# A change to a kernel

A Trainium2 kernel in Tile. Each change is traced through the code before it is run; then its result is given, and at the end why.

## The inputs

From the reference program:

~~~python
kernel_name = 'mk_adj_resnorm_d4_adj_64_1e2c82'
~~~

The reference program's inputs, by name, type and shape:

~~~text
x: float32 [16, 1024, 64]
adj: float32 [16, 1024, 1024]
nodemask: bool [16, 1024]
L0_gnn_W1: float32 [64, 128]
L0_gnn_b1: float32 [128]
L0_gnn_W2: float32 [128, 64]
L0_gnn_b2: float32 [64]
L1_gnn_W: float32 [3, 64, 64]
L1_gnn_b: float32 [3, 64]
L1_gnn_gamma: float32 [3, 64]
L1_gnn_beta: float32 [3, 64]
L2_gnn_W_neighbors: float32 [64, 64]
L2_gnn_W_self: float32 [64, 64]
L2_gnn_bias: float32 [1, 64]
~~~

## The kernel

This version passes the check below. Parts that the changes do not touch are left out, as marked.

~~~python
import itertools
from contextlib import ExitStack
import concourse.bass as bass
import concourse.tile as tile
from concourse import mybir
from concourse.bass import ds, ts
from concourse.masks import make_identity
from concourse._compat import with_exitstack
F32 = mybir.dt.float32
F16 = mybir.dt.float16
BF16 = mybir.dt.bfloat16
U8 = mybir.dt.uint8
U16 = mybir.dt.uint16
I32 = mybir.dt.int32
AF = mybir.ActivationFunctionType
ALU = mybir.AluOpType
AX = mybir.AxisListType
P = 128
T_THRESH = 10.0
MAGIC = 1.5 * 2.0**23
EPS = 1e-5
BIG = 2.0**60
TURN = 2
S = 6
NB, F = 64, 16
KC = 4
G8 = 8
@with_exitstack
def gnn_stack(
# ... lines 30 to 49 left out
):
    nc = tc.nc
    B, N, C = x.shape
    H = W1.shape[1]
    L = gW.shape[0]
    T = N // P
    HALF = N // 2
    V = nc.vector
    const = ctx.enter_context(tc.tile_pool(name="const", bufs=1))
    graph = ctx.enter_context(tc.tile_pool(name="graph", bufs=1))
    sorts = ctx.enter_context(tc.tile_pool(name="sorts", bufs=2))
    dil = ctx.enter_context(tc.tile_pool(name="dil", bufs=1))
    big = ctx.enter_context(tc.tile_pool(name="big", bufs=2))
    prod = ctx.enter_context(tc.tile_pool(name="prod", bufs=2))
    wts = ctx.enter_context(tc.tile_pool(name="wts", bufs=6))
    work = ctx.enter_context(tc.tile_pool(name="work", bufs=2))
    lay = ctx.enter_context(tc.tile_pool(name="lay", bufs=1))
    strm = ctx.enter_context(tc.tile_pool(name="strm", bufs=3))
    small = ctx.enter_context(tc.tile_pool(name="small", bufs=2))
    dram = ctx.enter_context(tc.tile_pool(name="dram", bufs=2, space=bass.MemoryType.DRAM))
    dram1 = ctx.enter_context(tc.tile_pool(name="dram1", bufs=1, space=bass.MemoryType.DRAM))
    ps_x = ctx.enter_context(tc.tile_pool(name="ps_x", bufs=3, space=bass.MemoryType.PSUM))
    ps_e = ctx.enter_context(tc.tile_pool(name="ps_e", bufs=3, space=bass.MemoryType.PSUM))
    ps_f = ctx.enter_context(tc.tile_pool(name="ps_f", bufs=1, space=bass.MemoryType.PSUM))
    ps_l = ctx.enter_context(tc.tile_pool(name="ps_l", bufs=1, space=bass.MemoryType.PSUM))
    def bank(pool, name, dt=F32):
        return pool.tile([P, 512 if dt == F32 else 1024], dt, tag="b", name=name)
    ident = const.tile([P, P], F32, name="ident")
    make_identity(nc, ident)
    ident16 = const.tile([P, P], F16, name="ident16")
    V.tensor_copy(ident16, ident)
    offdiag = const.tile([P, P], F16, name="offdiag")
    V.tensor_scalar(offdiag, ident, -1.0, 1.0, ALU.mult, ALU.add)
    one16 = const.tile([P, 2], F16, name="one16")
    V.memset(one16, 1.0)
    by_s = const.tile([P, 4, S], F32, name="by_s")
# ... lines 86 to 89 left out
    prows = []
    for i in range(2):
        t = const.tile([P, N], F16, name=f"prow{i}")
        nc.gpsimd.memset(t, 0.0)
        prows.append(t)
    mask8 = const.tile([P, B, T], U8, name="mask8")
    nc.sync.dma_start(out=mask8, in_=maskT)
    steps_in = [dram1.tile([TURN, P, C // 2, 2, 2, F], F16, name=f"steps{i}") for i in range(2)]
    rows_in = [dram1.tile([5, C, N], F16, name=f"rows{i}") for i in range(2 * TURN)]
    nosync = mybir.DependencyInfo(mybir.DependencyClass.NoSync, mybir.DependencyReason.DATA)
    before = {}
    def link(engine, ins):
        ins = getattr(ins, "ins", ins)
        if engine in before:
            tc.add_manual_dep(ins, before[engine].name, nosync, reason="in order")
        before[engine] = ins
    def transpose(out, in_, id_):
        link("PE", nc.tensor.transpose(out, in_, id_))
    def matmul(*args, **kw):
        link("PE", nc.tensor.matmul(*args, **kw))
# ... lines 110 to 113 left out
        def __init__(self, engine, name):
            self.engine, self.name = engine, name
        def __getattr__(self, op):
            call = getattr(self.engine, op)
            def do(*args, **kw):
                ins = call(*args, **kw)
                if Ordered.on:
                    link(self.name, ins)
                    if self.name == "DVE":
                        self.count(op, args[0])
                return ins
            return do
        def count(self, op, out):
            n = 1
            for d in out.shape[1:]:
                n *= d
            half = out.dtype in (F16, BF16)
            ns = dict(tensor_tensor_scan=2.1, scalar_tensor_tensor=1.05).get(op)
            if ns is None:
                ns = 0.53 if half else 1.05
                if op == "tensor_scalar":
                    ns /= 2
            Ordered.through = max(Ordered.through, Ordered.now) + 150 + ns * n
    V, A = Ordered(nc.vector, "DVE"), Ordered(nc.scalar, "ACT")
    waiting = []
    def later(*calls):
        item = list(calls)
        waiting.append(item)
        return item
    def finish(item):
        while item:
            item.pop(0)()
    def some_later():
        for item in waiting:
            if item:
                item.pop(0)()
        waiting[:] = [item for item in waiting if item]
    PE, PEV, PEN, PENV, HOLD, KEEP = "p", "pv", "pn", "pnv", "ph", "h"
    def pairs(a, k, j):
        v = a.rearrange("p (b s) -> p b s", s=2 * k)
        if j == k:
            return v[:, :, 0:k].unsqueeze(2), v[:, :, k : 2 * k].unsqueeze(2)
        v = v[:, :, j : 2 * k - j].rearrange("p b (g c s) -> p b g c s", c=2, s=j)
        return v[:, :, :, 0], v[:, :, :, 1]
    def ends(a, k, j):
        (ps, pn), (es, _) = a.ap
        return bass.AP(
            a.tensor, a.offset,
            [[ps, pn], [2 * k * es, N // (2 * k)], [(2 * k - j) * es, 2], [es, j]],
        )
    def kept_of(a, k, j):
        n = HALF if j == k else HALF // k * (k - j)
        return a[:, 0:n], a[:, 0:n].rearrange("p (b g s) -> p b g s", b=N // (2 * k), s=j)
    def slot(name):
        t = sorts.tile([P, 2 * N], F16, tag="s", name=name)
        return t.bitcast(F32), t[:, 0:N], t[:, N : 2 * N]
    def steps():
        k = 1
        while k < N:
            j = k
            while j:
                yield k, j
                j //= 2
            k *= 2
    swaps = [
        dram1.tile([P, HALF], F16, name=f"swaps{i}") for i, _ in enumerate(steps())
    ]
    def ranks_of(rows, alone):
        def extra(name):
            if not alone:
                return slot(name)
            t = strm.tile([P, N], F32, tag="a", name=name)
            h = t.bitcast(F16)
            return t, h[:, 0:N], h[:, N : 2 * N]
        ii = extra("ii")[0].bitcast(I32)
        nc.gpsimd.iota(ii, pattern=[[1, N]], base=0, channel_multiplier=0)
        _, r, d = slot("sr")
        V.tensor_copy(r, ii)
        spare = d
        for (k, j), kept in zip(reversed(list(steps())), reversed(swaps)):
            m = sorts.tile([P, HALF], F16, tag="m", name="m", bufs=2)
# ... lines 195 to 199 left out
            def kept_part(df=df, mf=mf):
                V.tensor_tensor(df, df, mf, ALU.mult)
            def both_sides(lo=lo, hi=hi, dv=dv):
                V.tensor_tensor(lo, lo, dv, ALU.add)
                V.tensor_tensor(hi, hi, dv, ALU.subtract)
            rest = later(kept_part, both_sides)
            yield
            finish(rest)
        def keep(y, a):
            for u in range(TURN):
                nc.sync.dma_start(out=rows[u][y], in_=a[u * C : (u + 1) * C, :])
        _, bj, f = extra("sb")
        V.tensor_scalar(bj, r, 1.0 / F, 1536.0 - 15.0 / 32.0, ALU.mult, ALU.add)
        V.tensor_scalar(bj, bj, -1536.0, None, ALU.add)
        keep(0, bj)
        V.tensor_scalar(f, bj, -float(F), None, ALU.mult)
        V.tensor_tensor(f, f, r, ALU.add)
        yield
        for y, cond, top in ((1, ALU.is_lt, 13.0), (3, ALU.is_ge, 23.0)):
            e, t = r, spare
            V.tensor_scalar(t, f, 10.0, 1024.0, cond, ALU.mult)
            V.tensor_scalar(e, f, -1.0, top, ALU.mult, ALU.add)
            V.tensor_tensor(e.bitcast(U16), e, t, ALU.mult)
            keep(y, e)
            if y == 1:
                V.tensor_tensor(t, e, bj, ALU.mult)
                keep(2, t)
            yield
    def sort_pair(b, rows, found, alone=False):
        v, _, _ = slot("sv")
        for u in range(TURN):
            for c2 in range(2):
                q0 = (u * 2 + c2) * (C // 2)
                nc.sync.dma_start(
# ... lines 234 to 236 left out
        for (k, j), kept in zip(steps(), swaps):
            v2, _, _ = slot("sv")
            m = sorts.tile([P, HALF], F16, tag="m", name="m", bufs=2)
# ... lines 240 to 256 left out
        t = small.tile([P, 6], F32, tag="span", name="span")
        bits = small.tile([P, 3], I32, tag="bits", name="bits")
# ... lines 259 to 269 left out
        scaled, _, _ = slot("sv")
# ... lines 271 to 273 left out
        back = dram.tile([P, 2], F32, name="back")
# ... lines 275 to 282 left out
        down, _, _ = slot("sv")
        V.tensor_copy(down[:, 0:F], scaled[:, 0:F])
        V.tensor_tensor(down[:, F:N], scaled[:, F:N], scaled[:, 0 : N - F], ALU.subtract)
        step, _, _ = slot("sv")
        V.tensor_tensor(step[:, 0 : N - 1], down[:, 0 : N - 1], down[:, 1:N], ALU.subtract)
        firsts, lasts = (a.rearrange("p (b f) -> p b f", f=F) for a in (down, step))
        V.tensor_scalar(lasts[:, :, F - 1 : F], firsts[:, :, 0:1], -1.0, None, ALU.mult)
        yield
        both = sorts.tile([P, 2 * N], F16, tag="s", name="sv")
# ... lines 292 to 304 left out
        if not alone:
            yield "4"
            yield from ranks_of(rows, False)
    def load_rows(rows, gr):
        for k in range(KC):
            nc.sync.dma_start(
                out=prows[gr % 2][32 * k : 32 * k + 10],
                in_=rows.rearrange("y (c q) n -> q y c n", c=2)[KC * gr + k],
            )
    def dilate(g, found):
        mk = small.tile([P, T], F32, tag="mk", name="mk")
        V.tensor_copy(mk, mask8[:, g, :])
        den = small.tile([P, 2, T], F32, tag="den", name="den", bufs=3)
        vt = graph.tile([P, T, N], F16, tag="vt", name="vt", bufs=2)
        def block_of(t):
            a = []
            for h in range(2):
                a.append(strm.tile([P, HALF], F32, tag="da", name="da", bufs=2))
                nc.sync.dma_start(out=a[h], in_=adj[g, ts(t, P), ts(h, HALF)])
            return a
        a = block_of(0)
        yield
        for t in range(T):
            sc = dil.tile([P, 2 * N], F16, tag="d", name="sc")
# ... lines 329 to 341 left out
            sk = small.tile([P, 5], F32, tag="sk", name="sk")
            G = nc.gpsimd
# ... lines 344 to 356 left out
            def edges(q=q, nb=nb):
                V.tensor_tensor(q, q, nb, ALU.mult)
            def own(q=q[:, ts(t, P)]):
                V.scalar_tensor_tensor(q, ident16, 0.25, q, ALU.mult, ALU.add)
            rest = later(edges, own)
# ... lines 362 to 384 left out
        rd = dram.tile([S, N], F16, name="rd")
        wd = dram.tile([S, N], F16, name="wd", bufs=3)
# ... lines 387 to 394 left out
        def wide_of(i):
            return by_s[:, i].unsqueeze(1).to_broadcast([P, T, S])
        pos = small.tile([P, T, S], F32, tag="pos", name="pos", bufs=1)
        nb1 = small.tile([P, T], F32, tag="nb1", name="nb1", bufs=1)
        rw = small.tile([P, T, 2 * S], F16, tag="rw", name="rw", bufs=1)
# ... lines 400 to 412 left out
        sc = dil.tile([P, 2 * N], F16, tag="d", name="sc")
# ... lines 414 to 416 left out
        found.append((vt, rd, wd, den))
    def mm(out, lhsT, rhs, start, stop, group=None):
        kw = {}
        if group is not None:
            kw = dict(tile_position=(0, 32 * group))
        matmul(out, lhsT=lhsT, rhs=rhs, start=start, stop=stop, skip_group_check=True, **kw)
    def quarters(a):
        return [(k, a[32 * k : 32 * k + 32]) for k in range(KC)]
    def word_part(gr, xw, k, part, alone=False):
        xi, t = part // 2, part % 2 * 4
        pa = bank(ps_x, "pa")
        for i in range(4):
            mm(
                pa[:, ts(i, P)], prows[gr % 2][:, ts(t + i, P)],
                words_by[:, k, xi * P : xi * P + P], True, True,
            )
        half = xw[:, xi, t : t + 4].rearrange("p t m -> p (t m)")
        if xi:
            A.activation(half, pa, AF.Abs)
        elif alone:
            V.tensor_scalar(half, pa, 0.0, 1.0, ALU.max, ALU.min)
        else:
            A.activation(half, pa, AF.Relu, bias=1.0, scale=-1.0)
    def word_end(xw, xi):
        whole = xw[:, xi].rearrange("p t m -> p (t m)")
        A.activation(whole, whole, AF.Relu, bias=1.0, scale=-1.0)
    def counts(vt, words, h, cc, dw):
        hs = ts(h, HALF)
        for k in range(KC):
            xw = words[k]
            x1 = bank(ps_x, "x1")
            for j in range(T):
                mm(x1, xw[:, 0, j], vt[:, j, hs], j == 0, j == T - 1)
                if j == T - 1:
                    A.activation(cc[:, k], x1, AF.Copy, bias=1024.0)
                yield
            x2 = bank(ps_x, "x2")
            for j in range(T):
                mm(x2, xw[:, 1, j], vt[:, j, hs], j == 0, j == T - 1)
                if j == T - 1:
                    A.activation(dw[:, 1, k], x2, AF.Copy)
                yield
                if j == 5:
                    mm(x1, neg16, cc[:, k], False, True)
                    A.activation(dw[:, 0, k], x1, AF.Copy, bias=1024.0)
                    yield
    class Unit:
        def __init__(self, gi, gr, h):
            self.gi, self.gr, self.h, self.hs = gi, gr, h, ts(h, HALF)
            self.mt, self.pr, self.q, self.pv, self.val = {}, {}, {}, {}, {}
            self.cc = big.tile([P, KC, HALF], F16, tag="cc", name="cc")
            self.dw = big.tile([P, 2, KC, HALF], F16, tag="dw", name="dw")
        def masks(self, s):
            mt = big.tile([P, KC, HALF], F16, tag="mt", name="mt", bufs=5)
            r = self.gi["rB"][s][:, self.hs]
            V.tensor_tensor(
                mt, self.cc, r.unsqueeze(1).to_broadcast([P, KC, HALF]), ALU.is_le
            )
            self.mt[s] = mt
        def products(self, s):
            mt = self.mt[s]
            pr = prod.tile([P, 2, KC * HALF], F16, tag="p", name="pr")
            V.tensor_tensor(
                pr,
                mt.rearrange("p k n -> p (k n)").unsqueeze(1).to_broadcast([P, 2, KC * HALF]),
                self.dw.rearrange("p a k n -> p a (k n)"), ALU.mult,
            )
            self.pr[s] = pr
        def words(self, s):
            pw, pr = bank(ps_e, "pw"), self.pr.pop(s)
            for k, o in quarters(pw):
                mm(o, subr[:, s, 32 * k : 32 * k + 32], rcs[self.gi["g"] % 2][:, self.hs], True, False, k)
            for a in range(2):
                for k, o in quarters(pw):
                    mm(o, red[:, a], pr[:, a, ts(k, HALF)], False, a == 1, k)
            q = work.tile([P, HALF], F16, tag="qq", name="qq")
            A.activation(q, pw, AF.Copy)
            self.q[s] = q
        def ranks(self, s):
            pv, q = bank(ps_e, "pv"), self.q.pop(s)
            for k, o in quarters(pv):
                mm(o, lead[:, 32 * k : 32 * k + 32], q, True, True, k)
            A.activation(pv, pv, AF.Relu, bias=thr, scale=BIG)
            self.pv[s] = pv
        def steps(self, s):
            pv, mt = self.pv.pop(s), self.mt.pop(s)
            for i in range(2):
                for k, o in quarters(pv):
                    mm(o, self.gi["txw"][:, KC * self.gr + k, i], mt[:, k], False, i == 1, k)
            val = work.tile([P, HALF], F32, tag="val", name="val", bufs=6)
            A.activation(val, pv, AF.Relu, scale=-1.0)
            return val
    def row_of(i):
        return 32 * (i % 4) + 8 * (i // 4)
    class Sums:
        def __init__(self, gi, gr):
            self.gi, self.gr, self.val = gi, gr, []
        def add(self, i):
            if i == 0:
                self.fc = bank(ps_f, "fc")
            f0 = 24 - 8 * i
            for j, val in enumerate(self.val):
                mm(self.fc[32 * j : 32 * j + 32], fin[:, f0 : f0 + 32], val, i == 0, i == 2, j)
            self.val = []
        def store(self):
            v = work.tile([P, HALF], F32, tag="sv", name="v", bufs=1)
            A.copy(v, self.fc)
            nc.sync.dma_start(out=self.gi["aggd"][self.gr], in_=v)
    def wide(name, tag=None, bufs=1):
        return lay.tile([P, HALF], F32, tag=tag or name, name=name, bufs=bufs)
    last_graph = []
    def stay_warm(n):
        for _ in range(n if last_graph else 0):
            matmul(
                bank(ps_x, "warm"), lhsT=ident16, rhs=rcs[0][:, 0:HALF], start=True, stop=True
            )
    def normalized(yT, name):
        yield PE
        pc = bank(ps_l, "pc")
        for t in range(T // 2):
            matmul(
                pc[:, ts(t, P)], lhsT=yT[:, ts(t, P)], rhs=center, start=True, stop=True
            )
        sq = wide("sq", tag="hw")
        A.activation(sq, pc, AF.Square)
        stay_warm(16)
        yield KEEP
        var = small.tile([P, T], F32, tag="var", name="var")
        V.tensor_reduce(var, sq.rearrange("p (t c) -> p t c", c=C), axis=AX.X, op=ALU.add)
        V.tensor_scalar(var, var, 1.0 / C, EPS, ALU.mult, ALU.add)
        rstd = small.tile([P, T], F32, tag="rstd", name="rstd")
        nc.gpsimd.tensor_tensor(rstd, var, neghalf, ALU.pow)
        yield KEEP
        dst = wide(name, tag="node")
        V.tensor_tensor(
            dst.rearrange("p (t c) -> p t c", c=C), pc.rearrange("p (t c) -> p t c", c=C),
            rstd.unsqueeze(2).to_broadcast([P, T, C]), ALU.mult,
        )
        return dst
    def turned(src):
        pt = bank(ps_l, "pt")
        for t in range(T // 2):
            transpose(pt[:, ts(t, P)], src[:, ts(t, P)], ident)
        return pt
    def block(src, j):
        o = (j % (T // 2)) * P + (j // (T // 2)) * C
        return src[:, o : o + C]
    def along(lhs, source, tiles=()):
        tiles = list(tiles)
        def fetch(n):
            for j in range(len(tiles), min(len(tiles) + n, T)):
                tiles.append(strm.tile([P, N], F32, tag="a", name="a"))
                nc.sync.dma_start(out=tiles[j], in_=source(j))
# ... lines 570 to 585 left out
    def flat(a):
        return a.rearrange("p h c -> p (h c)")
    def halves_in(dst, src):
        for h in range(2):
            nc.sync.dma_start(out=dst[h * C : (h + 1) * C], in_=src(h))
    def degrees(g, deg):
        def half_of(i):
            ac = strm.tile([P, HALF], F32, tag="ac", name="ac", bufs=1)
            j, h = divmod(i, 2)
            nc.sync.dma_start(out=ac, in_=adjT[g, ts(j, P), ts(h, HALF)])
            return ac
# ... lines 597 to 603 left out
    def held(g):
        tiles = []
        for i in range(6):
            t = wts.tile([P, 2, T, P], F16, tag="xw", name="xw").rearrange("p x t m -> p (x t m)")
            tiles.append(t.bitcast(F32))
        for i in range(2):
            t = big.tile([P, KC, HALF], F16, tag="cc", name="cc").rearrange("p k n -> p (k n)")
            tiles.append(t.bitcast(F32))
        for i in range(2):
            t = big.tile([P, 2, KC, HALF], F16, tag="dw", name="dw")
            t = t.rearrange("p a k n -> p (a k n)").bitcast(F32)
            tiles += [t[:, 0:N], t[:, N : 2 * N]]
        for i in range(2):
            t = prod.tile([P, 2, KC * HALF], F16, tag="p", name="pr")
# ... lines 618 to 624 left out
    def layers(g, aggd, wd, least, den, deg, rows=(), columns=()):
# ... lines 626 to 633 left out
        inv = dram.tile([2, N], F32, name="inv")
        x0 = wide("x0", tag="xa")
        halves_in(x0, lambda h: xT[g, :, ts(h, HALF)])
        mt = small.tile([P, HALF], U8, tag="mt", name="mt", bufs=1)
# ... lines 638 to 646 left out
        for i in range(S // 2):
            a = strm.tile([P, N], F32, tag="a", name="v").rearrange("p (s n) -> p s n", s=2)
# ... lines 649 to 654 left out
        byt = small.tile([3 * T, P], F32, tag="byt", name="byt", bufs=1)
# ... lines 656 to 681 left out
        py = bank(ps_l, "py")
# ... lines 683 to 692 left out
        x1 = wide("x1", tag="xa")
# ... lines 694 to 716 left out
        x2 = yield from normalized(y, "x2")
# ... lines 718 to 737 left out
        pa = yield from along(x3, lambda j: adjT[g, ts(j, P), :], columns)
# ... lines 739 to 749 left out
    def rows_of(g):
        return rows_in[g % (2 * TURN)]
    def sort_of(i, found, alone=False):
        rows = [rows_of(i * TURN + u) for u in range(TURN)]
        return sort_pair(i * TURN, rows, found, alone)
    def all_of(gen):
        for _ in gen:
            pass
    PLACE, BUSY, LATE = 2900, 4500, 4
    class Spread:
# ... lines 760 to 762 left out
        def __init__(self, gen, steps, first, end, wait=LATE):
            self.gen, self.steps, self.first, self.end, self.done = gen, steps, first, end, 0
            self.wait = wait
            self.next, self.held = "", 0
        def step(self, place):
            kind = self.next
            if "p" in kind:
# ... lines 770 to 780 left out
            if "v" in kind or ("h" in kind and "h" not in self.next):
                Spread.closed = place + 1
        def ready(self, place):
            if "h" in self.next:
                return place >= self.held + (2 if "p" in self.next else 1)
            if self.next[:1].isdigit() and place < self.held + int(self.next[0]):
                return False
            late = self.late(place)
            if late < 0 or (late < self.wait and Ordered.through - Ordered.now > BUSY):
                return False
            return "p" not in self.next or (
# ... lines 792 to 794 left out
            )
        def at(self, place):
            last = place + 1 >= self.end
            while self.gen is not None and (last or self.ready(place)):
                if "p" in self.next:
                    if Spread.taken and not last:
                        return
                    while Spread.owner not in (None, self):
                        Spread.owner.step(place)
                self.step(place)
        def late(self, place):
            if "h" in self.next:
                return self.end
            return place + 1 - self.first - (self.done + 1) * (self.end - self.first) / self.steps
    ROWS = 146
    SLOTS, n_sort = 2 * G8 * S, len(swaps)
    sorted_, parts, infos = [], [], {}
    def info(g):
        vt, rd, wd, den = parts.pop()
        infos[g] = dict(g=g, vt=vt, rd=rd, wd=wd, den=den, rB={})
        xs, back = sorted_[g // TURN]
        u = g % TURN
        least = small.tile([P, 2], F32, tag="least", name="least", bufs=3)
        for h in range(2):
            nc.sync.dma_start(out=least[h * C : (h + 1) * C], in_=back[u * C : (u + 1) * C])
        txw = graph.tile([P, C // 2, 2, 2, F], F16, tag="txw", name="txw", bufs=2)
        nc.sync.dma_start(
            out=txw.rearrange("p q i c f -> p (q i c f)"),
            in_=xs[u].rearrange("p q i c f -> p (q i c f)"),
        )
        nc.sync.dma_start(out=rcs[g % 2][0:S], in_=rd)
        infos[g].update(least=least, txw=txw)
    def units():
        for g in range(B):
            for gr in range(G8):
                for h in range(2):
                    yield g, gr, h
    all_units = list(units())
    n_units = len(all_units)
    def load_rank(g, s):
        r = graph.tile([P, N], F16, tag=f"rB{s}", name="rB")
        nc.sync.dma_start(out=r, in_=infos[g]["rd"][s].partition_broadcast(P))
        infos[g]["rB"][s] = r
    sorting, dilating = sort_of(0, sorted_, True), dilate(0, parts)
    Ordered.on = True
    for i, what in enumerate(sorting):
        if i == 0:
            onerow = strm.tile([P, N], F32, tag="a", name="onerow").bitcast(F16)[0:C, 0:N]
            nc.gpsimd.memset(onerow, 1.0)
            for r in rows_in:
                nc.sync.dma_start(out=r[4], in_=onerow)
            nothing = strm.tile([P, N], F32, tag="a", name="nothing").bitcast(F16)
            nc.gpsimd.memset(nothing, 0.0)
            for r in steps_in:
                for u in range(TURN):
# ... lines 850 to 856 left out
    all_of(dilating)
    Ordered.on, Ordered.through = False, 0
    neg16 = const.tile([P, P], F16, name="neg16")
    V.tensor_scalar(neg16, ident, -1.0, None, ALU.mult)
    ones = const.tile([P, P], F32, name="ones")
    nc.gpsimd.memset(ones, 1.0)
    neghalf = const.tile([P, T], F32, name="neghalf")
    nc.gpsimd.memset(neghalf, -0.5)
    icol = const.tile([P, 8], I32, name="icol")
    col = const.tile([P, 32], F32, name="col")
    def column(i):
        return col[:, i : i + 1]
    nc.gpsimd.iota(icol[:, 0:1], pattern=[[0, 1]], base=0, channel_multiplier=1)
# ... lines 870 to 872 left out
    PCOL, PHALF, PBLK = column(0), column(1), column(2)
    PODD, PF = column(3), column(4)
    V.scalar_tensor_tensor(PODD, PHALF, -2.0, PCOL, ALU.mult, ALU.add)
    V.scalar_tensor_tensor(PF, PBLK, -16.0, PCOL, ALU.mult, ALU.add)
    PEVEN = column(5)
    V.tensor_scalar(PEVEN, PODD, -1.0, 1.0, ALU.mult, ALU.add)
    def iota16(t, pattern):
        i = strm.tile([P, N], I32, tag="a", name="ioti")
        nc.gpsimd.iota(i[:, 0:P], pattern=pattern, base=0, channel_multiplier=0)
        V.tensor_copy(t, i[:, 0:P])
        return t
    setup = strm.tile([P, N], F32, tag="a", name="setup").bitcast(F16)
    iota_bb = iota16(setup[:, 0:P], [[1, NB], [0, 2]]).rearrange("p (b c) -> p b c", c=2)
    iota_f = iota16(setup[:, P : 2 * P], [[0, P // F], [1, F]])
    iota_c = iota16(setup[:, 2 * P : 3 * P], [[1, P // F], [0, F]])
    iota_w = iota16(setup[:, 3 * P : 4 * P], [[1, P]])
    lead = const.tile([P, P], F16, name="lead")
    sgn = column(7)
    V.tensor_scalar(sgn, PF, 9.0, 2.0, ALU.is_equal, ALU.mult)
    V.tensor_scalar(sgn, sgn, -1.0, None, ALU.add)
    lt = setup[:, 4 * P : 5 * P]
# ... lines 894 to 905 left out
    red = const.tile([P, 2, 32], F16, name="red")
# ... lines 907 to 911 left out
    subr = const.tile([P, S, P], F16, name="subr")
    fin = const.tile([P, 56], F32, name="fin")
# ... lines 914 to 939 left out
    qparts = const.tile([P, 3], F32, name="qparts")
# ... lines 941 to 943 left out
    by_row = strm.tile([P, N], F32, tag="a", name="by_row")[:, 0 : S * P]
# ... lines 945 to 954 left out
    rcs = []
    for i in range(2):
        t = const.tile([P, N], F16, name=f"ranks{i}")
# ... lines 958 to 961 left out
    scales = const.tile([P, 32], F32, name="scales")
# ... lines 963 to 967 left out
    base16 = const.tile([P, 1], F16, name="base16")
# ... lines 969 to 975 left out
    words_of = setup[:, 5 * P : 7 * P].rearrange("p (x b c) -> p x b c", x=2, c=2)
    pi = column(26)
    V.scalar_tensor_tensor(pi, column(8), -32.0, PCOL, ALU.mult, ALU.add)
    pw_ = const.tile([P, 8], F32, name="pw_")
    for y in range(5):
        V.tensor_scalar(pw_[:, 6:7], pi, 2.0 * y, None, ALU.is_equal)
        V.tensor_scalar(
            pw_[:, y : y + 1], pi, 2.0 * y + 1.0, pw_[:, 6:7], ALU.is_equal, ALU.add
        )
    slope, level = column(27), column(28)
    V.scalar_tensor_tensor(slope, pw_[:, 1:2], -2.0, pw_[:, 4:5], ALU.mult, ALU.add)
    V.scalar_tensor_tensor(level, pw_[:, 2:3], 2.0, pw_[:, 1:2], ALU.mult, ALU.add)
    V.tensor_tensor(level, level, pw_[:, 0:1], ALU.subtract)
    V.tensor_scalar(words_of[:, 0], iota_bb, slope, level, ALU.mult, ALU.add)
    V.tensor_scalar(slope, pw_[:, 4:5], -1.0, None, ALU.mult)
    V.tensor_tensor(level, pw_[:, 0:1], pw_[:, 4:5], ALU.add)
    V.tensor_tensor(level, level, pw_[:, 3:4], ALU.subtract)
    V.tensor_scalar(words_of[:, 1], iota_bb, slope, level, ALU.mult, ALU.add)
    for c2, mine in enumerate((PEVEN, PODD)):
        V.tensor_scalar(words_of[:, :, :, c2], words_of[:, :, :, c2], mine, None, ALU.mult)
    words_by = const.tile([P, KC, 2 * P], F16, name="words_by")
    nc.gpsimd.memset(words_by, 0.0)
    for k in range(KC):
        r = slice(32 * k, 32 * k + 32)
        V.tensor_copy(words_by[r, k], words_of[r].rearrange("p x b c -> p (x b c)"))
    load_rows(rows_of(0), 0)
    load_rows(rows_of(0), 1)
    words = {0: {}}
    for k in range(KC):
        words[0][k] = wts.tile([P, 2, T, P], F16, tag="xw", name="xw")
        for part in range(4):
            word_part(0, words[0][k], k, part, True)
        word_end(words[0][k], 1)
    all_of(sorting)
    info(0)
    for s in range(S):
        load_rank(0, s)
    def words_at(place):
        nq, at = divmod(place + 6, 4 * S)
        nq += 1
        k, j = divmod(at, 6)
        if nq >= B * G8:
            return
        if j == 0:
            words.setdefault(nq, {})[k] = wts.tile([P, 2, T, P], F16, tag="xw", name="xw")
        xi, j = divmod(j, 3)
        if j < 2:
            word_part(nq, words[nq][k], k, 2 * xi + j)
        else:
            word_end(words[nq][k], xi)
    live = {}
    def unit_of(u):
        g, gr, h = all_units[u]
        live[u] = Unit(infos[g], gr, h)
        return live[u], counts(infos[g]["vt"], words[g * G8 + gr], h, live[u].cc, live[u].dw)
    _, counting = unit_of(0)
    all_of(counting)
    live[0].masks(0)
    w1 = const.tile([P, 2, H], F32, name="w1")
    gw = const.tile([P, L, 2, C], F32, name="gw")
    wn = const.tile([P, 2, C], F32, name="wn")
    ws = const.tile([P, 2, C], F32, name="ws")
# ... lines 1038 to 1045 left out
    w2 = const.tile([H, C], F32, name="w2")
    nc.sync.dma_start(out=w2, in_=W2)
    vcol = const.tile([P, 3 + 3 * L], F32, name="vcol")
# ... lines 1049 to 1057 left out
    def vec(i):
        return vcol[:, i : i + 1]
    center = const.tile([P, P], F32, name="center")
# ... lines 1061 to 1064 left out
    for place in range(-6, 0):
        words_at(place)
    _, counting = unit_of(1)
    all_of(itertools.islice(counting, 68 // S))
    pairs_of, background, resident = {}, [], ()
    for y in range(n_units * S + S + 2):
        Ordered.on = y < n_units * S
        u, i = divmod(y, S)
        g, z = divmod(y, SLOTS)
        running = u < n_units
        if running and z == 0:
            infos[g]["aggd"] = dram.tile([G8, P, HALF], F32, name="aggd")
            deg = small.tile([P, 3, T], F32, tag="deg", name="deg")
            base = 2 * SLOTS * g
            if g == 0 and TURN < B:
                background.append(
                    Spread(sort_of(1, sorted_), 2 * n_sort + 12, 0, base + 2 * SLOTS + ROWS)
                )
            if g + 1 < B:
                background.append(Spread(dilate(g + 1, parts), 64, base, base + 168))
            background.append(
                Spread(degrees(g, deg), 2 * T + 2, base, base + 184)
# ... lines 1087 to 1107 left out
        q, p = divmod(y, 2 * S)
        nq = q + 1
        if running and p == 2 and nq + 1 < B * G8:
            load_rows(rows_of((nq + 1) // G8), (nq + 1) % G8)
        nu, sixth = divmod(y + 1, S)
        nu += 1
        if sixth == 0 and nu < n_units:
            _, counting = unit_of(nu)
        v, s = divmod(y + 1, S)
        if v < n_units:
            live[v].masks(s)
            some_later()
        v, s = divmod(y, S)
# ... lines 1121 to 1123 left out
        for half in range(2):
            if running:
# ... lines 1126 to 1128 left out
                if g % TURN and place == base + ROWS and g + 3 < B:
                    background.append(
                        Spread(
                            sort_of((g + 3) // TURN, sorted_), 2 * n_sort + 12, place,
                            place + 4 * SLOTS,
                        )
                    )
# ... lines 1136 to 1140 left out
            if running:
                words_at(2 * y + half)
            if nu < n_units:
                n = 2 * sixth + half
                all_of(itertools.islice(counting, 68 * (n + 1) // 12 - 68 * n // 12))
        if nu < n_units and sixth == S - 1:
            all_of(counting)
        if z >= SLOTS - S + 2 and g + 1 < B:
            load_rank(g + 1, z - (SLOTS - S + 2))
        if z < 2 and 0 < g < B:
            load_rank(g, S - 2 + z)
        if z == 1 and g == B:
# ... lines 1153 to 1161 left out
def program(shapes):
# ... lines 1163 to 1167 left out
    for name, (shape, dtype) in shapes.items():
        kind = "ExternalOutput" if name == "out" else "ExternalInput"
        dt = mybir.dt.from_np(dtype)
        args.append(nc.dram_tensor(f"{name}_dram", shape, dt, kind=kind).ap())
# ... lines 1172 to 1177 left out
    b, n, _ = x.shape
# ... lines 1179 to 1192 left out
def kernel(**inputs):
    from concourse.bass_utils import run_bass_kernel_spmd
    given = arrays_of(inputs)
    shapes = {name: (a.shape, a.dtype) for name, a in given.items()}
    shapes["out"] = shapes["x"]
    nc = program(shapes)
    r = run_bass_kernel_spmd(nc, [{f"{k}_dram": a for k, a in given.items()}], core_ids=[0])
    return r.results[0]["out_dram"]
~~~

## The check

Each version is built for the chip and then run in the instruction-level simulator with its race detector on. The run must end, and the outputs must be finite and agree with the reference within bounds. A version can fail by a data race, a semaphore race, a deadlock, NaN or inf, wrong values, a read of memory that it has not written, or a refusal by the build. The simulator fills memory that was never written with NaN and refuses most reads of bytes that still belong to an earlier tile. Tile gives a tile its slot at its first write; tiles of one tag take their slots in the order in which the code first writes them, while other ready work may be reordered; a deadlock over slots is found when the kernel is built.

## Change 1, to the kernel above

~~~diff
--- before.py
+++ after.py
@@ -1,4 +1,3 @@
-import itertools
 from contextlib import ExitStack
 import concourse.bass as bass
 import concourse.tile as tile
@@ -20,6 +19,10 @@
 MAGIC = 1.5 * 2.0**23
 EPS = 1e-5
 BIG = 2.0**60
+UNIT = 16.0 + 2.0**-3
+FULL = 8192.0
+COUNTED = 1024.0 + (FULL - 8.0) / UNIT
+HIGH = 16.0 + 2.0**-6
 TURN = 2
 S = 6
 NB, F = 64, 16
@@ -74,6 +77,10 @@
     ps_l = ctx.enter_context(tc.tile_pool(name="ps_l", bufs=1, space=bass.MemoryType.PSUM))
     def bank(pool, name, dt=F32):
         return pool.tile([P, 512 if dt == F32 else 1024], dt, tag="b", name=name)
+    def sums_bank(name):
+        return ps_x.tile([P, 512], F32, tag="x", name=name, bufs=2)
+    def side_bank(name):
+        return ps_x.tile([P, 512], F32, tag="y", name=name, bufs=1)
     ident = const.tile([P, P], F32, name="ident")
     make_identity(nc, ident)
     ident16 = const.tile([P, P], F16, name="ident16")
@@ -95,7 +102,7 @@
     mask8 = const.tile([P, B, T], U8, name="mask8")
     nc.sync.dma_start(out=mask8, in_=maskT)
     steps_in = [dram1.tile([TURN, P, C // 2, 2, 2, F], F16, name=f"steps{i}") for i in range(2)]
-    rows_in = [dram1.tile([5, C, N], F16, name=f"rows{i}") for i in range(2 * TURN)]
+    rows_in = [dram1.tile([3, C, N], F16, name=f"rows{i}") for i in range(2 * TURN)]
     nosync = mybir.DependencyInfo(mybir.DependencyClass.NoSync, mybir.DependencyReason.DATA)
     before = {}
     def link(engine, ins):
@@ -215,16 +222,12 @@
         V.tensor_scalar(f, bj, -float(F), None, ALU.mult)
         V.tensor_tensor(f, f, r, ALU.add)
         yield
-        for y, cond, top in ((1, ALU.is_lt, 13.0), (3, ALU.is_ge, 23.0)):
-            e, t = r, spare
-            V.tensor_scalar(t, f, 10.0, 1024.0, cond, ALU.mult)
-            V.tensor_scalar(e, f, -1.0, top, ALU.mult, ALU.add)
-            V.tensor_tensor(e.bitcast(U16), e, t, ALU.mult)
-            keep(y, e)
-            if y == 1:
-                V.tensor_tensor(t, e, bj, ALU.mult)
-                keep(2, t)
-            yield
+        e, t = r, spare
+        V.tensor_scalar(t, f, 15.0, 1024.0, ALU.is_lt, ALU.mult)
+        V.tensor_scalar(e, f, -1.0, 18.0, ALU.mult, ALU.add)
+        V.tensor_tensor(e.bitcast(U16), e, t, ALU.mult)
+        keep(1, e)
+        yield
     def sort_pair(b, rows, found, alone=False):
         v, _, _ = slot("sv")
         for u in range(TURN):
@@ -308,7 +311,7 @@
     def load_rows(rows, gr):
         for k in range(KC):
             nc.sync.dma_start(
-                out=prows[gr % 2][32 * k : 32 * k + 10],
+                out=prows[gr % 2][32 * k : 32 * k + 6],
                 in_=rows.rearrange("y (c q) n -> q y c n", c=2)[KC * gr + k],
             )
     def dilate(g, found):
@@ -423,43 +426,54 @@
     def quarters(a):
         return [(k, a[32 * k : 32 * k + 32]) for k in range(KC)]
     def word_part(gr, xw, k, part, alone=False):
-        xi, t = part // 2, part % 2 * 4
-        pa = bank(ps_x, "pa")
+        t = part * 4
+        pa = side_bank("pa")
         for i in range(4):
-            mm(
-                pa[:, ts(i, P)], prows[gr % 2][:, ts(t + i, P)],
-                words_by[:, k, xi * P : xi * P + P], True, True,
-            )
-        half = xw[:, xi, t : t + 4].rearrange("p t m -> p (t m)")
-        if xi:
-            A.activation(half, pa, AF.Abs)
-        elif alone:
-            V.tensor_scalar(half, pa, 0.0, 1.0, ALU.max, ALU.min)
+            mm(pa[:, ts(i, P)], prows[gr % 2][:, ts(t + i, P)], words_by[:, k], True, True)
+        half = xw[:, t : t + 4].rearrange("p t m -> p (t m)")
+        if alone:
+            V.tensor_scalar(half, pa, 0.0, UNIT, ALU.max, ALU.min)
         else:
-            A.activation(half, pa, AF.Relu, bias=1.0, scale=-1.0)
-    def word_end(xw, xi):
-        whole = xw[:, xi].rearrange("p t m -> p (t m)")
-        A.activation(whole, whole, AF.Relu, bias=1.0, scale=-1.0)
-    def counts(vt, words, h, cc, dw):
-        hs = ts(h, HALF)
+            A.activation(pa, pa, AF.Relu, bias=UNITS, scale=-1.0)
+            A.activation(half, pa, AF.Relu, bias=UNITS, scale=-1.0)
+    chain = []
+    def parts_of(x, unit, k):
+        tmp = {}
+        def bins():
+            mm(x, uncount, unit.cc[:, k], False, True)
+            tmp["h"] = work.tile([P, HALF], F16, tag="h16", name="h16", bufs=2)
+            A.activation(tmp["h"], x, AF.Copy, bias=HIGH - 2.0**-7 + 2.0**-12)
+        def high():
+            mm(x, neg16, tmp["h"], False, True)
+            tmp["l"] = work.tile([P, HALF], F16, tag="l16", name="l16", bufs=2)
+            A.activation(tmp["l"], x, AF.Copy, bias=32.0 * HIGH, scale=32.0)
+            y0 = side_bank("y0")
+            mm(y0, diff_h, tmp["h"], True, True)
+            A.activation(unit.dw[:, 0, k], y0, AF.Identity, bias=FIRST)
+        def low():
+            y1 = side_bank("y1")
+            mm(y1, diff_c, unit.cc[:, k], True, False)
+            mm(y1, diff_l, tmp["l"], False, True)
+            A.activation(unit.dw[:, 1, k], y1, AF.Copy)
+        return bins, high, low
+    def counts(unit, words):
+        vt, rc = unit.gi["vt"], rcs[unit.gi["g"] % 2]
         for k in range(KC):
-            xw = words[k]
-            x1 = bank(ps_x, "x1")
-            for j in range(T):
-                mm(x1, xw[:, 0, j], vt[:, j, hs], j == 0, j == T - 1)
-                if j == T - 1:
-                    A.activation(cc[:, k], x1, AF.Copy, bias=1024.0)
+            x = sums_bank("x")
+            for phase in range(3):
+                for n in range(3 * phase, 3 * phase + 3):
+                    if n == 0:
+                        mm(x, offset, rc[:, unit.hs], True, False)
+                    else:
+                        mm(x, words[k][:, n - 1], vt[:, n - 1, unit.hs], False, n == T)
+                if phase == 2:
+                    A.activation(
+                        unit.cc[:, k], x, AF.Copy, bias=COUNTED, scale=1.0 / UNIT
+                    )
+                if chain:
+                    chain.pop(0)()
                 yield
-            x2 = bank(ps_x, "x2")
-            for j in range(T):
-                mm(x2, xw[:, 1, j], vt[:, j, hs], j == 0, j == T - 1)
-                if j == T - 1:
-                    A.activation(dw[:, 1, k], x2, AF.Copy)
-                yield
-                if j == 5:
-                    mm(x1, neg16, cc[:, k], False, True)
-                    A.activation(dw[:, 0, k], x1, AF.Copy, bias=1024.0)
-                    yield
+            chain.extend(parts_of(x, unit, k))
     class Unit:
         def __init__(self, gi, gr, h):
             self.gi, self.gr, self.h, self.hs = gi, gr, h, ts(h, HALF)
@@ -528,7 +542,7 @@
     def stay_warm(n):
         for _ in range(n if last_graph else 0):
             matmul(
-                bank(ps_x, "warm"), lhsT=ident16, rhs=rcs[0][:, 0:HALF], start=True, stop=True
+                side_bank("warm"), lhsT=ident16, rhs=rcs[0][:, 0:HALF], start=True, stop=True
             )
     def normalized(yT, name):
         yield PE
@@ -842,7 +856,7 @@
             onerow = strm.tile([P, N], F32, tag="a", name="onerow").bitcast(F16)[0:C, 0:N]
             nc.gpsimd.memset(onerow, 1.0)
             for r in rows_in:
-                nc.sync.dma_start(out=r[4], in_=onerow)
+                nc.sync.dma_start(out=r[2], in_=onerow)
             nothing = strm.tile([P, N], F32, tag="a", name="nothing").bitcast(F16)
             nc.gpsimd.memset(nothing, 0.0)
             for r in steps_in:
@@ -858,6 +872,17 @@
     Ordered.on, Ordered.through = False, 0
     neg16 = const.tile([P, P], F16, name="neg16")
     V.tensor_scalar(neg16, ident, -1.0, None, ALU.mult)
+    diff_l = const.tile([P, P], F16, name="diff_l")
+    V.tensor_copy(diff_l[:, 0:2], ident[:, 0:2])
+    V.tensor_tensor(diff_l[:, 2:P], ident[:, 2:P], ident[:, 0 : P - 2], ALU.subtract)
+    diff_h = const.tile([P, P], F16, name="diff_h")
+    V.tensor_scalar(diff_h, diff_l, 2.0**-5, None, ALU.mult)
+    diff_c = const.tile([P, P], F16, name="diff_c")
+    V.tensor_copy(diff_c, diff_l)
+    V.memset(diff_c[:, 0:2], 0.0)
+    offset = const.tile([P, P], F16, name="offset")
+    nc.gpsimd.memset(offset, 0.0)
+    nc.gpsimd.memset(offset[32:33], -FULL / 1024.0)
     ones = const.tile([P, P], F32, name="ones")
     nc.gpsimd.memset(ones, 1.0)
     neghalf = const.tile([P, T], F32, name="neghalf")
@@ -886,6 +911,14 @@
     iota_f = iota16(setup[:, P : 2 * P], [[0, P // F], [1, F]])
     iota_c = iota16(setup[:, 2 * P : 3 * P], [[1, P // F], [0, F]])
     iota_w = iota16(setup[:, 3 * P : 4 * P], [[1, P]])
+    uncount = const.tile([P, P], F16, name="uncount")
+    firsts = setup[:, 4 * P : 5 * P]
+    V.tensor_copy(firsts, iota16(setup[:, 5 * P : 6 * P], [[0, NB], [1, 2]]))
+    V.tensor_scalar(firsts, firsts, PCOL, UNIT + FULL / 1024.0, ALU.is_equal, ALU.mult)
+    V.scalar_tensor_tensor(uncount, ident, -UNIT, firsts, ALU.mult, ALU.add)
+    FIRST, UNITS = column(18), column(19)
+    V.tensor_scalar(FIRST, PCOL, 2.0, -HIGH / 32.0, ALU.is_lt, ALU.mult)
+    nc.gpsimd.memset(UNITS, UNIT)
     lead = const.tile([P, P], F16, name="lead")
     sgn = column(7)
     V.tensor_scalar(sgn, PF, 9.0, 2.0, ALU.is_equal, ALU.mult)
@@ -973,63 +1006,56 @@
     V.tensor_scalar(thr, last, 1.0e6, 0.5, ALU.mult, ALU.add)
     V.tensor_tensor(thr, thr, pb[:, 0:1], ALU.add)
     V.tensor_scalar(thr, thr, -BIG, None, ALU.mult)
-    words_of = setup[:, 5 * P : 7 * P].rearrange("p (x b c) -> p x b c", x=2, c=2)
+    words_of = setup[:, 5 * P : 6 * P].rearrange("p (b c) -> p b c", c=2)
     pi = column(26)
     V.scalar_tensor_tensor(pi, column(8), -32.0, PCOL, ALU.mult, ALU.add)
     pw_ = const.tile([P, 8], F32, name="pw_")
-    for y in range(5):
+    for y in range(3):
         V.tensor_scalar(pw_[:, 6:7], pi, 2.0 * y, None, ALU.is_equal)
         V.tensor_scalar(
             pw_[:, y : y + 1], pi, 2.0 * y + 1.0, pw_[:, 6:7], ALU.is_equal, ALU.add
         )
     slope, level = column(27), column(28)
-    V.scalar_tensor_tensor(slope, pw_[:, 1:2], -2.0, pw_[:, 4:5], ALU.mult, ALU.add)
-    V.scalar_tensor_tensor(level, pw_[:, 2:3], 2.0, pw_[:, 1:2], ALU.mult, ALU.add)
-    V.tensor_tensor(level, level, pw_[:, 0:1], ALU.subtract)
-    V.tensor_scalar(words_of[:, 0], iota_bb, slope, level, ALU.mult, ALU.add)
-    V.tensor_scalar(slope, pw_[:, 4:5], -1.0, None, ALU.mult)
-    V.tensor_tensor(level, pw_[:, 0:1], pw_[:, 4:5], ALU.add)
-    V.tensor_tensor(level, level, pw_[:, 3:4], ALU.subtract)
-    V.tensor_scalar(words_of[:, 1], iota_bb, slope, level, ALU.mult, ALU.add)
+    V.tensor_scalar(slope, pw_[:, 2:3], 32.0, None, ALU.mult)
+    V.scalar_tensor_tensor(level, pw_[:, 0:1], -32.0, pw_[:, 1:2], ALU.mult, ALU.add)
+    V.tensor_scalar(words_of, iota_bb, slope, level, ALU.mult, ALU.add)
     for c2, mine in enumerate((PEVEN, PODD)):
-        V.tensor_scalar(words_of[:, :, :, c2], words_of[:, :, :, c2], mine, None, ALU.mult)
-    words_by = const.tile([P, KC, 2 * P], F16, name="words_by")
+        V.tensor_scalar(words_of[:, :, c2], words_of[:, :, c2], mine, None, ALU.mult)
+    words_by = const.tile([P, KC, P], F16, name="words_by")
     nc.gpsimd.memset(words_by, 0.0)
     for k in range(KC):
         r = slice(32 * k, 32 * k + 32)
-        V.tensor_copy(words_by[r, k], words_of[r].rearrange("p x b c -> p (x b c)"))
+        V.tensor_copy(words_by[r, k], words_of[r].rearrange("p b c -> p (b c)"))
     load_rows(rows_of(0), 0)
     load_rows(rows_of(0), 1)
-    words = {0: {}}
+    words = {}
+    def words_for(nq, k):
+        w = words.setdefault(nq, {})
+        if k % 2 == 0:
+            both = wts.tile([P, 2, T, P], F16, tag="xw", name="xw")
+            w[k], w[k + 1] = both[:, 0], both[:, 1]
+        return w[k]
     for k in range(KC):
-        words[0][k] = wts.tile([P, 2, T, P], F16, tag="xw", name="xw")
-        for part in range(4):
-            word_part(0, words[0][k], k, part, True)
-        word_end(words[0][k], 1)
+        for part in range(2):
+            word_part(0, words_for(0, k) if not part else words[0][k], k, part, not part)
     all_of(sorting)
     info(0)
     for s in range(S):
         load_rank(0, s)
     def words_at(place):
-        nq, at = divmod(place + 6, 4 * S)
+        nq, at = divmod(place + 7, 4 * S)
         nq += 1
         k, j = divmod(at, 6)
-        if nq >= B * G8:
+        if nq >= B * G8 or j % 3:
             return
-        if j == 0:
-            words.setdefault(nq, {})[k] = wts.tile([P, 2, T, P], F16, tag="xw", name="xw")
-        xi, j = divmod(j, 3)
-        if j < 2:
-            word_part(nq, words[nq][k], k, 2 * xi + j)
-        else:
-            word_end(words[nq][k], xi)
+        w = words[nq][k] if j else words_for(nq, k)
+        word_part(nq, w, k, j // 3)
     live = {}
     def unit_of(u):
         g, gr, h = all_units[u]
         live[u] = Unit(infos[g], gr, h)
-        return live[u], counts(infos[g]["vt"], words[g * G8 + gr], h, live[u].cc, live[u].dw)
-    _, counting = unit_of(0)
-    all_of(counting)
+        return counts(live[u], words[g * G8 + gr])
+    all_of(unit_of(0))
     live[0].masks(0)
     w1 = const.tile([P, 2, H], F32, name="w1")
     gw = const.tile([P, L, 2, C], F32, name="gw")
@@ -1062,10 +1088,11 @@
     for h in range(2):
         b_ = center[h * C : (h + 1) * C, h * C : (h + 1) * C]
         V.tensor_scalar(b_, b_, -1.0 / C, None, ALU.add)
-    for place in range(-6, 0):
+    for place in range(-7, 0):
         words_at(place)
-    _, counting = unit_of(1)
-    all_of(itertools.islice(counting, 68 // S))
+    counting = unit_of(1)
+    for _ in range(4):
+        next(counting)
     pairs_of, background, resident = {}, [], ()
     for y in range(n_units * S + S + 2):
         Ordered.on = y < n_units * S
@@ -1078,7 +1105,7 @@
             base = 2 * SLOTS * g
             if g == 0 and TURN < B:
                 background.append(
-                    Spread(sort_of(1, sorted_), 2 * n_sort + 12, 0, base + 2 * SLOTS + ROWS)
+                    Spread(sort_of(1, sorted_), 2 * n_sort + 11, 0, base + 2 * SLOTS + ROWS)
                 )
             if g + 1 < B:
                 background.append(Spread(dilate(g + 1, parts), 64, base, base + 168))
@@ -1109,10 +1136,10 @@
         nq = q + 1
         if running and p == 2 and nq + 1 < B * G8:
             load_rows(rows_of((nq + 1) // G8), (nq + 1) % G8)
-        nu, sixth = divmod(y + 1, S)
+        nu, sixth = divmod(y + 2, S)
         nu += 1
         if sixth == 0 and nu < n_units:
-            _, counting = unit_of(nu)
+            counting = unit_of(nu)
         v, s = divmod(y + 1, S)
         if v < n_units:
             live[v].masks(s)
@@ -1129,7 +1156,7 @@
                 if g % TURN and place == base + ROWS and g + 3 < B:
                     background.append(
                         Spread(
-                            sort_of((g + 3) // TURN, sorted_), 2 * n_sort + 12, place,
+                            sort_of((g + 3) // TURN, sorted_), 2 * n_sort + 11, place,
                             place + 4 * SLOTS,
                         )
                     )
@@ -1141,10 +1168,9 @@
             if running:
                 words_at(2 * y + half)
             if nu < n_units:
-                n = 2 * sixth + half
-                all_of(itertools.islice(counting, 68 * (n + 1) // 12 - 68 * n // 12))
-        if nu < n_units and sixth == S - 1:
-            all_of(counting)
+                next(counting)
+            elif chain:
+                chain.pop(0)()
         if z >= SLOTS - S + 2 and g + 1 < B:
             load_rank(g + 1, z - (SLOTS - S + 2))
         if z < 2 and 0 < g < B:
~~~

### Trace

1. The hunks, in order.
 - Removes `import itertools`; adds `UNIT`, `FULL`, `COUNTED`, `HIGH`.
 - `ps_x`: helpers `sums_bank` (tag "x", 2 bufs) and `side_bank` (tag "y", 1 buf).
 - `rows_in` shrinks from 5 to 3 rows; `ranks_of` keeps rows 0 and 1; `load_rows` loads 6 partitions instead of 10.
 - `word_part`, `parts_of`, `counts`: one word plane instead of two; a global list `chain` holds deferred work that writes `unit.dw`.
 - `stay_warm` uses `side_bank`; the ones row becomes `r[2]`.
 - New constants `diff_l`, `diff_h`, `diff_c`, `offset`, `uncount`, `FIRST` (column 18), `UNITS` (column 19).
 - `words_of` and `words_by` lose a plane; `words_for` puts two k in one `xw` tile; `words_at` shifts to `place + 7`.
 - Main loop: four `next(counting)` up front, `divmod(y + 2, S)`, one `next(counting)` per half; the final `all_of(counting)` is removed. Spread counts change from 12 to 11.

2. PSUM banks. Each tile is [128, 512] F32 or [128, 1024] F16, 2048 bytes, one bank. `ps_x` now holds 2 + 1 = 3, `ps_e` 3, `ps_f` 1, `ps_l` 1: 8 in all, the number the Trainium skill's PSUM page gives. Every printed use of `bank(ps_x, ...)` has been replaced, so no third tag appears in the printed lines.

3. Can slots of "x" or "y" deadlock? For "y", `pa` is written by four matmuls and read by ACT before another side tile is made; `y0` and `y1` are each finished inside one closure. For "x", x(k) is last used by `high` of k, popped in the second phase of k+1; x(k+2) is first written after that. Two slots suffice.

4. Rows. `rearrange("y (c q) n -> q y c n", c=2)` on 3 rows gives 3*2 = 6 partitions per q, matching `32 * k + 6`. Row 0 is `bj`, row 1 is `e`, row 2 is `onerow`. The weights loop `range(3)` sets columns 0 to 2 of `pw_`, and `slope`/`level` read only 0, 1, 2. Partitions 6 to 31 stay zero from the memset of `prows`. Consistent.

5. New constants. `uncount` reads `firsts`, whose bytes are written by the preceding `tensor_copy`; `setup[:, 5P:6P]` is used as scratch and later rewritten as `words_of`, whole. `diff_h` and `diff_c` read `diff_l`, which is written over 0:2 and 2:P. `offset[32:33]` starts on a quadrant and multiplies row 32 of `rcs`, whose filling is left out. GpSimd touches SBUF only here. Any other user of columns 18 and 19 would be in left-out lines.

6. Word tiles. `words_for(0, k)` runs for part 0, and for even k creates both halves; odd k returns `both[:, 1]`. For nq = 1, k = 0 is written at places -7 and -4, k = 1 at -1 and 2, k = 2 at 5 and 8, k = 3 at 11 and 14. Unit 2 starts counting at y = 4, place 8, and reaches k = 3 at place 17. The words are ready in time.

7. `counts`, run by hand. The loop is `for k in range(KC)`, `for phase in range(3)`, with one `yield` per phase: 4 * 3 = 12 yields. The line `chain.extend(parts_of(x, unit, k))` stands at the level of the k loop, after the phase loop. For k it therefore executes only when the generator is resumed after the third yield of that k. For k = 3 that is a resumption after yield 12, i.e. a thirteenth `next`.

8. Unit 0: `all_of(unit_of(0))` runs to exhaustion, so the thirteenth resumption happens and the chain ends with the three closures of k = 3. Unit 1's first three phases pop them. So unit 0's `dw` is complete: `dw[:, 0, 3]` by `high`, `dw[:, 1, 3]` by `low`.

9. Unit 1: four `next(counting)` before the loop. In the loop `nu, sixth = divmod(y + 2, S)`, `nu += 1`: y = 0 gives nu = 1, sixth = 2; y = 3 gives sixth = 5. Two halves per y give 4 * 2 = 8 more. The total is 12. Does anything give the thirteenth? The removed lines `if nu < n_units and sixth == S - 1: all_of(counting)` would have done it. At y = 4, sixth = 0 and `counting = unit_of(nu)` rebinds the name; the old generator is dropped while suspended at yield 12. Its last `chain.extend` never runs.

10. Could the chain still hold k = 3 by another path? In unit 1, k = 0's closures are appended at next 4 and popped at nexts 4, 5, 6; k = 2's are popped at nexts 10, 11, 12. After next 12 the chain is empty. Unit 2's first three phases find nothing to pop. `elif chain: chain.pop(0)()` only pops what was appended. A middle unit has twelve nexts over sixth 0 to 5, so it loses its k = 3 closures too, and so does the last unit.

11. Consequence. `unit.dw` is a tile [P, 2, KC, HALF] with printed writes only in `high` (`unit.dw[:, 0, k]`) and `low` (`unit.dw[:, 1, k]`). For unit 1 the slices at k = 3 are never written. `products` reads the whole: `self.dw.rearrange("p a k n -> p a (k n)")` in a `tensor_tensor` with `ALU.mult`. Which of E, F or G is this? Unit 1's tile is the second of tag "dw" with `bufs=2`, so it gets the slot unit 0 did not use; the k = 3 bytes of that slot have not been written by any printed line. The first read is of unwritten memory. Even in unit 2 the bytes would be unit 0's old data under a new tile. The call to `products` lies in partly unseen loop lines, but `words` and the aggregation depend on it for every unit.

12. Remaining places. `cc` is written by `counts` itself in phase 2 before yield 12, so it is complete and `masks` is sound. Unit nu's first write to `cc` comes at its third next, y = 6nu - 7, after the last `masks` of unit nu - 2 at y = 6nu - 8, so that reuse of two slots holds. New `work` tiles h16 and l16 add 4 KiB; `words_by` gives 1 KiB back; the total cannot be formed.

13. Forecast. The certain fault on every schedule is the lost `chain.extend` of k = 3 for each unit from 1 on: `products` of unit 1 reads a quarter of `dw` that nothing wrote. The expected first failure is a read of unwritten memory; NaN in the products would be the same fault under another name.

Verdict before the run: it reads memory that it has not written, or goes out of bounds (chance of passing: 4 in 100).

### Result

The version read memory that it had not written, or went out of bounds.

~~~text
RuntimeError: Attempt to read data for sbuf tensor dw_1752 (id: 286) accessed memory that's partially uninitialized
~~~

## Trying a fix

Steps 7 to 11 found it. The message's `dw_1752` (id 286) is a `dw` tile, and "partially uninitialized" fits its missing k = 3 slices. Each later unit's twelfth yield precedes the last `chain.extend`. The repair must queue those closures before that yield, leaving the pop order unchanged.

~~~diff
--- before.py
+++ after.py
@@ -473,6 +473,7 @@
                 if chain:
                     chain.pop(0)()
+                if phase == 2:
+                    chain.extend(parts_of(x, unit, k))
                 yield
-            chain.extend(parts_of(x, unit, k))
     class Unit:
         def __init__(self, gi, gr, h):
~~~

Twelve resumptions now queue all four k. The next unit's first three phases pop the k = 3 closures at y = 6nu - 2 and 6nu - 1; after the last unit `elif chain` does. The two "x" slots still suffice and no tile is added. The remaining risk is numeric and was hidden: below 1024 an F16 `cc` steps by 0.5, so a small first bin may round to 1023.5 and upset `uncount`. Left-out users of columns 18 and 19 are another risk. Chance of passing: 68 in 100.

The patched version passed the check.

The run confirms that the moved `chain.extend` closes the uninitialized read and that the check's comparison holds; the patched version was not run on a chip. The patch cures the fault: the k = 3 slices are now computed. It keeps the whole change and adds no order beyond that work. The try's "must" was too strict: draining each generator with `all_of(counting)` before the name is rebound would also have queued the closures, after the twelfth yield. The forecast's 1023.5 for a small first bin guessed at the left-out filling of row 32 of `rcs`; no run shows harm from it.

## Why change 1 failed

The rule that decides the case is Python's generator order, from the code: what stands behind a `yield` runs only on the next resumption, and a generator dropped while suspended never reaches it. Before the change nothing stood behind the last `yield` of `counts`, and `all_of(counting)` at `sixth == S - 1` drained the generator of each unit from 1 on besides.

A chip would be harmed (not run): the code never computes those slices, so stale SBUF bytes enter the products.

The trace in hindsight. The forecast and its cause were right. Steps 7, 9 and 10 decided it.

Step 3 has a false detail: `pa` "read by ACT" is wrong for the set-up's part 0, where `alone` is true and the Vector engine reads it through `V.tensor_scalar`; ACT reads the others.

The result settles step 13's alternatives, NaN or an unwritten read, for the unwritten read. Step 11 rested on the partly unseen call to `products`, step 5 on the unseen filling of row 32 of `rcs` and users of columns 18 and 19. The patched version's pass settles the latter for the simulator only.

To carry over. When a change swaps draining a generator for a fixed number of `next` calls, count the yields against the calls and look for work placed after the last `yield`, since that work does not run when there are no more calls than yields.
